# A change to a kernel

A Trainium2 kernel in raw Bass. Each change is traced through the code before it is run; then its result is given, and at the end why.

## The inputs

The reference program's inputs, by name, type and shape:

~~~text
x: float32 [50000, 128]
src: int32 [25000]
dst: int32 [25000]
edge_attr_64: float32 [25000, 64]
edge_weight: float32 [25000]
L0_gnn_W1: float32 [128, 128]
L0_gnn_b1: float32 [128]
L0_gnn_W2: float32 [128, 128]
L0_gnn_b2: float32 [128]
L1_gnn_Wqk: float32 [128, 128]
L1_gnn_bqk: float32 [128]
L1_gnn_Wv: float32 [128, 128]
L1_gnn_bv: float32 [128]
L1_gnn_Wo: float32 [128, 128]
L1_gnn_bo: float32 [128]
L1_gnn_gamma: float32 [128]
L1_gnn_beta: float32 [128]
L2_gnn_We1: float32 [320, 32]
L2_gnn_be1: float32 [32]
L2_gnn_We2: float32 [32, 128]
L2_gnn_be2: float32 [128]
L2_gnn_Wn1: float32 [256, 64]
L2_gnn_bn1: float32 [64]
L2_gnn_Wn2: float32 [64, 128]
L2_gnn_bn2: float32 [128]
L3_gnn_W: float32 [128, 128]
L3_gnn_b: float32 [128]
L3_gnn_gamma: float32 [128]
L3_gnn_beta: float32 [128]
~~~

## The kernel

This version passes the check below. Parts that the changes do not touch are left out, as marked.

~~~python
import math
from contextlib import ExitStack, contextmanager
import concourse.bass as bass
from concourse import mybir
F32 = mybir.dt.float32
BF16 = mybir.dt.bfloat16
F16 = mybir.dt.float16
I32 = mybir.dt.int32
ALU = mybir.AluOpType
ACT = mybir.ActivationFunctionType
AX_X = mybir.AxisListType.X
P = 128
D = 128
N = 50000
E = 25000
HEDGES = 10000
G = 4
NT = 200
# ... lines 19 to 21 left out
NHI, LO_BITS, NLO = 98, 9, 512
NN = NHI * NLO
# ... lines 24 to 30 left out
ZERO = 3200
XC = 2560
# ... lines 33 to 39 stand in the diff
K_LAST = K_EDGE + NT
# ... lines 41 to 49 left out
def pipeline(eng, n, parts, slots=2):
# ... lines 51 to 71 left out
def bounded(eng, count, *parts):
    with eng.Fori(0, count - 1, 2) as i:
        for part in parts:
            part(i, 0)
            part(i + 1, 1)
def bounded_from(eng, first, count, *parts):
    with eng.Fori(first, count - 1, 2) as i:
        for part in parts:
            part(i, 0)
            part(i + 1, 1)
# ... lines 82 to 114 left out
def build(nc, t, debug):
    root = ExitStack()
    with root:
# ... lines 118 to 123 stand in the diff
        sum_d = dram("sum_d", (NGE * P, G * P))
        src_d = dram("src_d", (EP,))
# ... lines 126 to 132 left out
        def sb(name, shape, dt=F32, ctx=root):
            return ctx.enter_context(nc.sbuf_tensor(f"{name}_{stage[0]}", shape, dt))
        def sem(name):
            return nc.alloc_semaphore(f"{name}_{stage[0]}")
# ... lines 137 to 141 left out
        K = sb("K", [P, K_COLS])
        ident = K[:, K_ID:K_ID + P]
        last_row = K[:, K_LAST:K_LAST + 1]
        edge_no = K[:, K_EDGE:K_EDGE + NT]
# ... lines 146 to 150 left out
        dstI = sb("dstI", [P, NT], I32)
# ... lines 152 to 155 left out
        ginv_dst = sb("ginv_dst", [P, NT])
        rg_dst = sb("rg_dst", [P, NT])
# ... lines 158 to 160 left out
        he_last = [sb("he_last0", [P, D]), sb("he_last1", [P, D])]
# ... lines 162 to 166 left out
        W = {n: sb("w_" + n, [P, D]) for n in
             ("W1", "W2", "Wvo", "We1a", "We1b", "We1c", "We2", "Wn1a", "Wn1b", "Wn2", "W3")}
        Wscore = sb("Wscore", [P, D + 1])
        urow = sb("urow", [1, 2 * TW])
        R = {n: sb("r_" + n, [P, D]) for n in ("b1", "b2", "bo", "bvo", "gamma", "beta", "bgamma", "bbeta", "b3")}
        C = {n: sb("c_" + n, [P, 1]) for n in ("be1", "be2", "bn1", "bqk", "bv")}
# ... lines 173 to 175 left out
        bank = [root.enter_context(nc.psum_tensor(f"bank{i}", [P, 512], F32)) for i in range(8)]
        passed = {n: sem("passed_" + n) for n in ("pool", "dve", "act", "pe", "sp")}
        def hold(name, eng, s, value):
            eng.wait_ge(s, value)
            eng.sem_inc(passed[name], 1)
        def rows_of(table, g, width, first=0):
# ... lines 182 to 222 left out
        def gather(pool, out, table, index, s):
            pool.indirect_dma_start(out=out, out_offset=None, in_=table,
                                    in_offset=bass.IndirectOffsetOnAxis(ap=index, axis=0)).then_inc(s, 16)
        def groups_of_low(eng):
            return eng.value_load(low_groups[0:1, 0:1], min_val=4, max_val=NGE)
        def steps_behind(eng):
            return eng.value_load(low_groups[0:1, 1:2], min_val=2, max_val=NH - 20)
        def pre_count(g, s, dmas):
            return (g - s) * (8 * dmas) + 16 * dmas
        with phase() as c:
# ... lines 233 to 235 left out
            rows = sb("rows", [NT // 2, 3, 2, P], I32, c)
            rowsF = sb("rowsF", [NT // 2, 4, 2, P], F32, c)
            wq, wv, wo, wqT, wvT = (sb(f"ld_{n}", [P, D], F32, c) for n in ("q", "v", "o", "qT", "vT"))
            tmpF, nextF = (sb(n, [P, NT], F32, c) for n in ("tmpF", "nextF"))
# ... lines 240 to 242 left out
            before = sb("before", [NT // 2, 2], I32, c)
# ... lines 244 to 248 left out
            deg = {n: sb("deg_" + n, [NHI, NLO], F32, c) for n in ("s", "h", "d")}
            a = {n: sb("a_" + n, [NHI, NLO], F32, c) for n in ("x", "y", "w", "root")}
# ... lines 251 to 258 stand in the diff
            mask = combine = sb("mask", [P, 2, G, G * P], F32, c)
# ... lines 260 to 271 left out
            add = sb("add", [P, 2, G, D], F32, c)
            junk = sb("junk", [P, G * P], F32, c)
            later = sb("later", [P, 3, G], F32, c)
# ... lines 275 to 286 stand in the diff
                    "loads", "zeroed", "zero_ready", "vec", "columns_ps", "columns_in", "weights_ps", "act_link", "rows_out",
                    "x_copied", "hot_ready", "lows_ready", "hot_used", "deg_ready", "root_ready", "totals_ready", "offsets_ps",
                    "meta_ready", "meta_out", "groups_ready", "cols_ready", "cols_ps", "set_up", "firsts_ready"))
            ms_in = [sem(f"ms_in{s}") for s in range(2)]
            q = [{n: sem(f"c{conv}_{n}") for n in (
# ... lines 292 to 295 left out
            er_in, bc_in, sums_out, sums_back, bcd_in, bcs_in = (
                [[sem(f"c{conv}_{n}{s}") for s in range(2)] for conv in range(2)]
                for n in ("er_in", "bc_in", "sums_out", "sums_back", "bcd_in", "bcs_in"))
            group_sums, he_bank, comb_bank, side = [bank[3], bank[4]], [bank[3], bank[4]], [bank[5], bank[6]], bank[7]
# ... lines 300 to 309 left out
            plan = [(wq[:, :], t["L1_gnn_Wqk"]), (wv[:, :], t["L1_gnn_Wv"]), (wo[:, :], t["L1_gnn_Wo"]),
# ... lines 311 to 321 left out
            plan += [(R[dst][:, :], t[n].partition_broadcast(P)) for dst, n in
                     (("b1", "L0_gnn_b1"), ("b2", "L0_gnn_b2"), ("bo", "L1_gnn_bo"), ("gamma", "L1_gnn_gamma"),
# ... lines 324 to 331 stand in the diff
            with nc.Block() as block:
                @block.sync
                def _(sp):
                    for dst, src in first_plan:
                        sp.dma_start(dst, src, allow_slow_non_contiguous=True).then_inc(first_loads, 16)
                    sp.dma_start(K0[:, :], t["consts"][:, K_COLS:K_COLS + Z_COLS]).then_inc(k0_in, 16)
                    for dst, src in plan[10:20]:
                        sp.dma_start(dst, src, allow_slow_non_contiguous=True).then_inc(loads, 16)
# ... lines 340 to 342 left out
                    for dst, src in plan[20:]:
                        sp.dma_start(dst, src, allow_slow_non_contiguous=True).then_inc(loads, 16)
                    sp.wait_ge(groups_ready, 1)
                    n = groups_of_low(sp)
                    sp.wait_ge(set_up, 1)
# ... lines 348 to 352 left out
                    def stages(conv):
# ... lines 354 to 365 left out
                        def load_back(g, s):
# ... lines 367 to 373 left out
                            sp.dma_start(bcs[:, s, :], src_d[bass.ds(g * (G * P), G * P)].partition_broadcast(P)).then_inc(
# ... lines 375 to 386 stand in the diff
                            store_sums(i - 2, 0)
# ... lines 388 to 391 left out
                        store_sums(n - 2, 0)
# ... lines 393 to 409 stand in the diff
                    nc.gpsimd.memset(base[:, :], math.e)
                    nc.gpsimd.memset(eps[:, :], EPS).then_inc(zero_ready, 1)
                    nc.gpsimd.memset(high_rows[:, :, :], 1.0).then_inc(zero_ready, 1)
                    nc.gpsimd.memset(carry[:, :, :, :], 0.0).then_inc(zero_ready, 1)
                    nc.gpsimd.memset(meta[:, :, :], 0.0).then_inc(zero_ready, 1)
                    pool.wait_ge(src_ready, 1)
                    def gathering(conv):
                        e = q[conv]
                        def gathers(g, s):
                            pool.wait_ge(e["h_ready"], g + 1)
                            nc.gpsimd.tensor_copy(ix[:, s, :], srcI[:, bass.ds(g * G, G)]).then_inc(e["ix_ready"], 1)
                            hold("pool", pool, e["ix_ready"], g + 1)
# ... lines 422 to 430 stand in the diff
                    pool.wait_ge(groups_ready, 1)
                    n = groups_of_low(pool)
                    pool.wait_ge(set_up, 1)
# ... lines 434 to 459 left out
                def _(pe):
                    pe.wait_ge(first_loads, 16 * len(first_plan))
# ... lines 462 to 466 left out
                    last.then_inc(columns_ps, 1)
# ... lines 468 to 486 stand in the diff
                    def sources(ready, b, of_low=False):
                        pe.wait_ge(hot_ready, ready)
                        pe.wait_ge(lows_ready, ready)
                        for j in range(G):
                            last = nc.tensor.matmul(bank[0][0:NHI, :], hot[:, b, j, 0:NHI], lows[:, b, j, :], start=False, stop=False,
                                                    skip_group_check=True)
                            if of_low:
                                last = nc.tensor.matmul(bank[1][0:NHI, :], hot[:, b, j, NHI:], lows[:, b, j, :], start=False,
                                                        stop=False, skip_group_check=True)
                        last.then_inc(hot_used, 1)
                    def destinations(ready, b):
                        pe.wait_ge(col_ready, ready)
                        for j in range(G):
                            last = nc.tensor.matmul(bank[2][0:NHI, :], hot[:, b, j, 0:NHI], lows[:, b, j, :], start=False, stop=False,
                                                    skip_group_check=True)
                        last.then_inc(col_used, 1)
                    def stages(conv):
# ... lines 504 to 507 left out
                        def sums(g, s):
# ... lines 509 to 516 left out
                            last.then_inc(e["sums_ps"], 1)
# ... lines 518 to 525 stand in the diff
                        if conv == 0:
                            bounded(pe, n, sums)
                        else:
# ... lines 529 to 534 stand in the diff
                            nc.tensor.matmul(side[:, D:D + 1], edge_cols[:, 1, :], ones[:, 0:1], start=True, stop=True)
                        nc.tensor.matmul(side[:, 0:D], edgesT[:, :, :].rearrange("p b r -> p (b r)"), weight[conv][:, :], start=True,
# ... lines 537 to 551 left out
                        def combined(g, s):
                            pe.wait_ge(e["he_ready"], g + 2)
                            pe.wait_ge(e["combine_ready"], g + 3)
                            pe.wait_ge(e["add_ready"], g + 1)
# ... lines 556 to 558 left out
                                                            he[:, s, k, :], start=k == 0, stop=k == j)
# ... lines 560 to 592 stand in the diff
                                last = nc.tensor.matmul(side[:, 256:256 + D],
# ... lines 594 to 600 stand in the diff
                    stages(0)
                    stages(1)
                @block.scalar
                def _(act):
                    act.preload_act_table(ACT.Sqrt)
                    act.sem_inc(q[0]["h_ready"], 2)
                    act.sem_inc(lows_ready, 3)
# ... lines 608 to 627 stand in the diff
                            last = nc.scalar.activation(lows[:, b, j, :], iota[:, :], ACT.Sign,
                                                        bias=split["ls"][:, bass.ds(at * G + j, 1)])
                        last.then_inc(lows_ready, 1)
                    def stages(conv):
# ... lines 632 to 636 left out
                        act.sem_inc(e["add_ready"], 2)
                        def relus(g, s):
                            if conv == 0:
                                signs(g * 2, 4, g, 5)
                                act.wait_ge(e["mixed"], g + 1)
                                nc.scalar.activation(root[:, s, :], tmp[:, s, 2, :], ACT.Sqrt, bias=eps[:, :],
                                                     scale=1.0 / D).then_inc(e["rooted"], 1)
                            act.wait_ge(e["scaled"], g + 1)
                            act.wait_ge(e["sums_ps"], g + 1)
                            if conv == 0:
                                for j in range(G):
                                    last = nc.scalar.activation(h[:, s, j, :], er[:, s, j, :], ACT.Relu, bias=nb[:, s, j:j + 1],
                                                                scale=rs[:, s, j:j + 1])
# ... lines 650 to 654 left out
                        def sums(g, s):
                            act.wait_ge(e["sums_ps"], g + 3)
                            hold("act", act, sums_out[conv][s], (g - s) * 8 + 16)
                            nc.scalar.activation(edgesT[:, 0, bass.ds(g, 1)], group_sums[s][:, 0:1], ACT.Copy)
# ... lines 659 to 664 stand in the diff
                            for j in range(G):
                                last = nc.scalar.activation(he[:, s, j, :], he_bank[j // 2][:, (j % 2) * TW:(j % 2) * TW + D], ACT.Copy,
                                                            scale=binv[:, s, j:j + 1])
                            last.then_inc(e["he_ready"], 1)
                        def additions(g, s):
                            act.wait_ge(e["comb_ps"], g + 3)
                            hold("act", act, e["landed"], g + 1)
                            if conv == 0:
                                last = nc.scalar.activation(add[:, s, :, :], comb_bank[s][:, :].rearrange("p (j f) -> p j f", j=G),
                                                            ACT.Copy)
                            else:
                                for j in range(G):
                                    last = nc.scalar.activation(add[:, s, j, :], comb_bank[s][:, j * P:(j + 1) * P], ACT.Copy,
# ... lines 678 to 684 stand in the diff
                                signed(g, s, 0)
                            additions(g, s)
# ... lines 687 to 700 stand in the diff
                def _(dve):
                    count = [0]
                    def link(ins):
                        count[0] += 1
                        ins.then_inc(vec, 1)
                        dve.wait_ge(vec, count[0])
# ... lines 707 to 714 left out
                    dve.sem_inc(col_ready, 3)
                    dve.wait_ge(first_loads, 16 * len(first_plan))
                    nc.vector.tensor_copy(rowsF[:, 0:3, :, :], rows[:, :, :, :]).then_inc(columns_in, 1)
                    dve.wait_ge(columns_ps, 1)
                    nc.vector.tensor_copy(srcI[:, :], columns[0]).then_inc(src_ready, 1)
# ... lines 720 to 741 left out
                    def halves(whole, hi, lo):
                        link(nc.vector.tensor_single_scalar(tmpI[:, :], whole[:, :], LO_BITS, ALU.arith_shift_right))
                        link(nc.vector.tensor_copy(split[hi][:, 0:NT], tmpI[:, :]))
                        link(nc.vector.tensor_single_scalar(tmpI[:, :], whole[:, :], NLO - 1, ALU.bitwise_and))
                        link(nc.vector.tensor_copy(split[lo][:, 0:NT], tmpI[:, :]))
# ... lines 747 to 751 left out
                    link(nc.vector.tensor_scalar(cnt[:, :], cnt[:, :], -5.0, float(NH), ALU.mult, ALU.add))
# ... lines 753 to 766 stand in the diff
                        link(nc.vector.tensor_copy(out_row[:, :], nextF[:, :]))
                        link(nc.vector.tensor_scalar(tmpF[:, :], dstF[:, 1:NT + 1], float(N), None, ALU.is_lt))
# ... lines 769 to 773 left out
                    def sources(k, b, at, free, of_low=False):
                        dve.wait_ge(hot_used, k + free)
                        for j in range(G):
                            for part, hi in enumerate(("hs", "hl") if of_low else ("hs",)):
                                last = nc.vector.tensor_scalar(hot[:, b, j, part * NHI:(part + 1) * NHI], iota[:, 0:NHI],
                                                               split[hi][:, bass.ds(at * G + j, 1)], None, ALU.is_equal)
                        last.then_inc(hot_ready, 1)
                    def destinations(k, b, free):
                        dve.wait_ge(col_used, k + free)
                        for j in range(G):
                            at = bass.ds(k * G + j, 1)
# ... lines 785 to 809 stand in the diff
                        dve.wait_ge(root_ready, 1)
                        link(nc.vector.reciprocal(a["root"][:, :], a["root"][:, :]))
                        link(nc.vector.tensor_tensor(a["w"][:, :], a["w"][:, :], a["root"][:, :], ALU.mult))
# ... lines 813 to 825 stand in the diff
                        link(nc.vector.tensor_copy(deg["d"][:, :], bank[2][0:NHI, :]))
                        link(nc.vector.memset(a["y"][:, :], 1.0))
                        link(nc.vector.tensor_tensor_scan(z, a["y"][:, :], deg["d"][:, :], 0.0, ALU.mult, ALU.add))
                        nc.vector.tensor_copy(totals[:, :], z[:, NLO - 1:NLO]).then_inc(totals_ready, 1)
# ... lines 830 to 838 left out
                        link(nc.vector.tensor_scalar(a["x"][:, :], node[:, :], float(N), None, ALU.is_lt))
                        link(nc.vector.tensor_scalar(a["y"][:, :], a["y"][:, :], -1.0, 1.0, ALU.mult, ALU.add))
# ... lines 841 to 847 stand in the diff
                    def stages(conv):
# ... lines 849 to 869 left out
                        def scales(g, s):
                            dve.wait_ge(e["rooted"], g + 1)
                            nc.vector.reciprocal(rs[:, s, :], root[:, s, :]).then_inc(e["inverted"], 1)
                            dve.wait_ge(e["inverted"], g + 1)
# ... lines 874 to 889 stand in the diff
# ... lines 890 to 907 left out
                            if conv == 0:
# ... lines 909 to 925 stand in the diff
# ... lines 926 to 929 left out
                            if conv == 0:
# ... lines 931 to 940 left out
                                nc.vector.tensor_tensor(later[:, 2, :], dump[:, :], now, ALU.subtract).then_inc(e["later_link"], 1)
# ... lines 942 to 958 left out
                        def inverted(g, s):
                            dve.wait_ge(e["he_ps"], g + 3)
                            for b in range(2):
                                last = nc.vector.tensor_tensor(
                                    binv[:, s, 2 * b:2 * b + 2], he_bank[b][:, D:D + TW + 1:TW],
                                    counts[:, bass.ds(g * G + 2 * b, 2)], ALU.add)
                            last.then_inc(e["count_link"], 1)
                            dve.wait_ge(e["count_link"], g + 1)
                            nc.vector.reciprocal(binv[:, s, :], binv[:, s, :]).then_inc(e["binv_ready"], 1)
# ... lines 968 to 977 stand in the diff
                                addressed(g - 1, 1 - s)
                            counted(g, s)
                            inverted(g, s)
# ... lines 981 to 983 left out
# ... lines 984 to 1008 stand in the diff
# ... lines 1009 to 1013 left out
        S = 4
# ... lines 1015 to 1618 left out
        with phase() as c:
# ... lines 1620 to 1622 left out
            B = 2 * G
# ... lines 1624 to 1968 left out
~~~

## The check

Each version is built for the chip and then run in the instruction-level simulator with its race detector on. The run must end, and the outputs must be finite and agree with the reference within bounds. A version can fail by a data race, a semaphore race, a deadlock, NaN or inf, wrong values, a read of memory that it has not written, or a refusal by the build. The simulator fills memory that was never written with NaN and refuses most reads of bytes that still belong to an earlier tile.

## Change 1, to the kernel above

~~~diff
--- before.py
+++ after.py
@@ -33,7 +33,7 @@
 TW = 132
 RW = 260
 EPS = 1e-5
-M_ONE, M_INDEX, M_GINV, M_Q, M_BARE, M_ROOT, M_DINV, M_CHIGH = range(8)
+M_ONE, M_INDEX, M_GINV, M_Q, M_BARE, M_ROOT = range(6)
 V_SUM, V_COUNT = 2 * D, 2 * D + 1
 K_ID = 0
 K_EDGE = K_ID + P
@@ -118,6 +118,7 @@
         def dram(name, shape):
             return nc.dram_tensor(name, shape, F32, kind="ExternalOutput" if debug else "Internal").ap()
         meta_d = dram("meta_d", (NN, 8))
+        dc_d = dram("dc_d", (NN, 2))
         sum1_d = dram("sum1_d", (ZERO * (NGE + 12), D))
         x1_d = dram("x1_d", (2 * XC * (NGE + 6), D))
         n_d = dram("n_d", (NN, XW))
@@ -251,8 +252,8 @@
             a["z"] = sb("a_z", [NHI, NLO + 1], F32, c)
             totals = sb("totals", [NHI, 1], F32, c)
             meta = sb("meta", [NHI, NLO, 8], F32, c)
-            low = sb("low", [P, NT], F32, c)
-            last_low = sb("last_low", [P, NT], F32, c)
+            low = ginv_dst
+            last_low = rg_dst
             bc, bcd, bcs = (sb(n, [P, 2, G * P], F32, c) for n in ("bc", "bcd", "bcs"))
             ix = sb("ix", [P, 2, G], I32, c)
             er, h = (sb(n, [P, 2, G, D], F32, c) for n in ("er", "h"))
@@ -275,12 +276,13 @@
             to = sb("to", [P, 2, G], I32, c)
             to_all = sb("to_all", [P, NT], I32, c)
             dump = sb("dump", [P, G], F32, c)
-            ms = sb("ms", [P, 2, G, 8], F32, c)
+            ms = sb("ms", [P, 2, G, 2], F32, c)
+            dc = sb("dc", [NHI, NLO, 2], F32, c)
             dinv = sb("dinv", [P, NT], F32, c)
             last_cols = sb("last_cols", [P, 2 * G], F32, c)
             weight = [W["W1"], W["W2"]]
-            first_loads, k0_in, src_ready, col_ready, col_used = (sem(n) for n in (
-                "first_loads", "k0_in", "src_ready", "col_ready", "col_used"))
+            first_loads, k0_in, src_ready, col_ready, col_used, low_in, dc_ready, dc_out = (sem(n) for n in (
+                "first_loads", "k0_in", "src_ready", "col_ready", "col_used", "low_in", "dc_ready", "dc_out"))
             loads, zeroed, zero_ready, vec, columns_ps, columns_in, weights_ps, act_link, rows_out, x_copied, \
                 hot_ready, lows_ready, hot_used, deg_ready, root_ready, totals_ready, offsets_ps, meta_ready, meta_out, \
                 groups_ready, cols_ready, cols_ps, set_up, firsts_ready = (sem(n) for n in (
@@ -324,8 +326,10 @@
                       ("beta", "L1_gnn_beta"), ("bgamma", "L3_gnn_gamma"), ("bbeta", "L3_gnn_beta"), ("b3", "L3_gnn_b"))]
             def pieces(ap, rows=4):
                 return ap.rearrange("(a b c) f -> b a (c f)", a=2, c=rows)
-            def clear(eng, first, count, rows=4):
-                eng.dma_start(pieces(sum1_d[bass.ds(first, count), :], rows), pieces(t["x"][N:N + count, :], rows)).then_inc(zeroed, 16)
+            def clear(eng, first, count, rows=5):
+                zeros = meta[0:80, 0:rows * (D // 8), :].rearrange("p l m -> p (l m)")
+                eng.dma_start(sum1_d[bass.ds(first, count), :].rearrange("(p b c) f -> p b (c f)", p=80, c=rows),
+                              zeros.unsqueeze(1).to_broadcast([80, count // (80 * rows), rows * D])).then_inc(zeroed, 16)
             def copy_x(eng, to_first, from_first, count):
                 eng.dma_start(pieces(x1_d[bass.ds(to_first, count), :]), pieces(t["x"][bass.ds(from_first, count), :])).then_inc(
                     x_copied, 16)
@@ -375,12 +379,15 @@
                                 bcs_in[conv][s], 16)
                         def behind(i, b):
                             if conv == 0:
-                                clear(sp, n * ZERO + (i * (ZERO // 5) + 6 * ZERO), ZERO // 5)
+                                clear(sp, n * ZERO + (i * (ZERO // 5) + 6 * ZERO), ZERO // 5, 4)
                             else:
                                 copy_x(sp, n * (2 * XC) + i * (2 * XC // 5), ((n * 5 + i) % NH) * (2 * XC // 5), 2 * XC // 5)
+                        if conv == 0:
+                            sp.wait_ge(zero_ready, 4)
                         load_bc(0, 0)
                         load_bc(1, 1)
                         if conv == 0:
+                            clear(sp, 4 * ZERO, ZERO)
                             clear(sp, 5 * ZERO, ZERO)
                         with sp.Fori(2, n - 1, 2) as i:
                             load_bc(i, 0)
@@ -393,17 +400,22 @@
                         store_sums(n - 1, 1)
                         bounded(sp, m, behind)
                         bounded_from(sp, 2, n, load_back)
-                        sp.wait_ge(meta_ready, conv + 1)
-                        sp.dma_start(meta_d.rearrange("(p l) m -> p (l m)", p=NHI),
-                                     meta[:, :, :].rearrange("p l m -> p (l m)")).then_inc(meta_out, 16)
-                        if conv == 0:
+                        if conv == 1:
+                            sp.wait_ge(meta_ready, 1)
+                            sp.dma_start(meta_d.rearrange("(p l) m -> p (l m)", p=NHI),
+                                         meta[:, :, :].rearrange("p l m -> p (l m)")).then_inc(meta_out, 16)
+                        else:
+                            sp.wait_ge(dc_ready, 1)
+                            sp.dma_start(dc_d.rearrange("(p l) m -> p (l m)", p=NHI),
+                                         dc[:, :, :].rearrange("p l m -> p (l m)")).then_inc(dc_out, 16)
                             sp.wait_ge(firsts_ready, 1)
                             sp.dma_start(first_d.rearrange("(a r p) -> r a p", a=2, p=P), firsts[:, :, :]).then_inc(rows_out, 16)
                     stages(0)
                     stages(1)
                     hold("sp", sp, zeroed, n * 16 + m * 16 + 96)
                     hold("sp", sp, x_copied, n * 16 + m * 16)
-                    sp.wait_ge(meta_out, 32)
+                    sp.wait_ge(meta_out, 16)
+                    sp.wait_ge(dc_out, 16)
                     sp.wait_ge(rows_out, 48)
                 @block.gpsimd
                 def _(pool):
@@ -422,9 +434,9 @@
                             for j in range(G):
                                 gather(pool, er[:, s, j, :], t["x"] if conv == 0 else sum1_d[0:NN + G * P, :], ix[:, s, j:j + 1], er_in[conv][s])
                             if conv == 1:
-                                pool.wait_ge(meta_out, 16)
+                                pool.wait_ge(dc_out, 16)
                                 for j in range(G):
-                                    gather(pool, ms[:, s, j, :], meta_d, ix[:, s, j:j + 1], ms_in[s])
+                                    gather(pool, ms[:, s, j, :], dc_d, ix[:, s, j:j + 1], ms_in[s])
                         return gathers
                     gathering(0)(0, 0)
                     gathering(0)(1, 1)
@@ -468,19 +480,21 @@
                     pe.wait_ge(cols_ready, 1)
                     nc.tensor.matmul(side[:, 300:301], ones, cnt[:, :], start=True, stop=True)
                     nc.tensor.matmul(side[:, 301:302], edge_cols[:, 0, :], ones[:, 0:1], start=True, stop=True).then_inc(cols_ps, 1)
-                    pe.wait_ge(loads, 16 * len(plan))
-                    nc.tensor.transpose(bank[4][:, 0:D], wq[:, :], ident)
-                    nc.tensor.transpose(bank[4][:, D:2 * D], wv[:, :], ident).then_inc(weights_ps, 1)
-                    pe.wait_ge(act_link, 1)
-                    nc.tensor.matmul(bank[5][:, 0:D], wqT[:, :], wqT[:, :], start=True, stop=True)
-                    nc.tensor.matmul(bank[5][:, D:D + 1], wqT[:, :], C["bqk"][:, :], start=True, stop=True)
-                    nc.tensor.matmul(bank[5][0:1, 256:256 + D], C["bqk"][:, :], wqT[:, :], start=True, stop=True)
-                    nc.tensor.matmul(bank[5][0:1, 256 + D:256 + D + 1], C["bqk"][:, :], C["bqk"][:, :], start=True, stop=True)
                     pe.wait_ge(groups_ready, 1)
-                    nc.tensor.matmul(bank[7][:, 0:D], wvT[:, :], wo[:, :], start=True, stop=True)
-                    nc.tensor.matmul(bank[7][:, D:2 * D], C["bv"][:, :].to_broadcast([P, P]), wo[:, :], start=True,
-                                     stop=True).then_inc(weights_ps, 1)
+                    def weight_products():
+                        nc.tensor.transpose(bank[5][:, 0:D], wq[:, :], ident)
+                        nc.tensor.transpose(bank[5][:, D:2 * D], wv[:, :], ident).then_inc(weights_ps, 1)
+                        pe.wait_ge(act_link, 1)
+                        nc.tensor.matmul(bank[6][:, 0:D], wqT[:, :], wqT[:, :], start=True, stop=True)
+                        nc.tensor.matmul(bank[6][:, D:D + 1], wqT[:, :], C["bqk"][:, :], start=True, stop=True)
+                        nc.tensor.matmul(bank[6][0:1, 256:256 + D], C["bqk"][:, :], wqT[:, :], start=True, stop=True)
+                        nc.tensor.matmul(bank[6][0:1, 256 + D:256 + D + 1], C["bqk"][:, :], C["bqk"][:, :], start=True, stop=True)
+                        nc.tensor.matmul(bank[5][:, 0:D], wvT[:, :], wo[:, :], start=True, stop=True)
+                        nc.tensor.matmul(bank[5][:, D:2 * D], C["bv"][:, :].to_broadcast([P, P]), wo[:, :], start=True,
+                                         stop=True).then_inc(weights_ps, 1)
                     n = groups_of_low(pe)
+                    pe.wait_ge(set_up, 1)
+                    m = steps_behind(pe)
                     pe.sem_inc(hot_used, 6)
                     pe.wait_ge(set_up, 1)
                     pe.sem_inc(col_used, 6)
@@ -518,8 +532,8 @@
                             if conv == 0:
                                 sources(g * 2 + 5, 5)
                         def counted_before(g, s):
-                            for k in range(3):
-                                destinations(g * 3 + (k + 1), 3 - s * 3 + k)
+                            for k in range(2):
+                                destinations(g * 2 + (k + 2), 4 - s * 2 + k)
                         def counted_and_sums(g, s):
                             counted_before(g, s)
                             sums(g, s)
@@ -529,6 +543,8 @@
                             sums(0, 0)
                             counted_and_sums(1, 1)
                             bounded_from(pe, 2, n, counted_and_sums)
+                        if conv == 0:
+                            pe.wait_ge(loads, 16 * len(plan))
                         pe.wait_ge(e["sums_in"], n + 2)
                         if conv == 0:
                             pe.wait_ge(cols_ready, 2)
@@ -560,33 +576,30 @@
                             last.then_inc(e["comb_ps"], 1)
                         def counted_first(g, s):
                             if conv == 0:
-                                sources(n * 2 + (g * 3 + 1), 3 - s * 3)
+                                sources(n * 2 + m + (g * 3 + 1), 3 - s * 3)
                             else:
-                                destinations(n * 3 + (g * 2 + 2), 2 - s * 2)
+                                destinations(n * 2 + (g * 3 + 1), 3 - s * 3)
                         def counted_rest(g, s):
-                            if conv == 0:
-                                sources(n * 2 + (g * 3 + 2), 4 - s * 3)
-                                sources(n * 2 + (g * 3 + 3), 5 - s * 3)
-                            else:
-                                destinations(n * 3 + (g * 2 + 3), 3 - s * 2)
+                            for k in range(1, 3):
+                                if conv == 0:
+                                    sources(n * 2 + m + (g * 3 + (k + 1)), 3 - s * 3 + k)
+                                else:
+                                    destinations(n * 2 + (g * 3 + (k + 1)), 3 - s * 3 + k)
                         def slot(g, s):
                             hyperedges(g, s)
                             counted_first(g, s)
                             combined(g, s)
                             counted_rest(g, s)
                         hyperedges(0, 0)
+                        if conv == 0:
+                            bounded(pe, m, lambda i, b: sources(n * 2 + (i + 4), b + 4))
                         combined(0, 0)
                         slot(1, 1)
                         bounded_from(pe, 2, n, slot)
                         counted_first(n, 0)
                         counted_rest(n, 0)
-                        m = steps_behind(pe)
-                        def behind(i, b):
-                            if conv == 0:
-                                sources(n * 5 + (i + 4), b)
-                            else:
-                                destinations(n * 5 + (i + 4), b)
-                        bounded(pe, m, behind)
+                        if conv == 1:
+                            bounded(pe, m, lambda i, b: destinations(n * 5 + (i + 4), b))
                         pe.wait_ge(e["last_cols_ready"], 1)
                         for s in range(2):
                             for k in range(G):
@@ -594,7 +607,10 @@
                                                         last_cols[:, s * G + k:s * G + k + 1].to_broadcast([P, P]), he[:, s, k, :],
                                                         start=s + k == 0, stop=s + k == G)
                         last.then_inc(e["last_ps"], 1)
-                        if conv == 1:
+                        if conv == 0:
+                            pe.wait_ge(e["add_ready"], n + 2)
+                            weight_products()
+                        else:
                             pe.wait_ge(totals_ready, 1)
                             nc.tensor.matmul(bank[0][0:NHI, 0:1], K0[0:NHI, Z_AFTER:Z_AFTER + NHI], totals[:, :], start=True,
                                              stop=True).then_inc(offsets_ps, 1)
@@ -608,20 +624,13 @@
                     for dst, src in plan[0:10]:
                         act.dma_start(dst, src, allow_slow_non_contiguous=True).then_inc(loads, 16)
                     act.wait_ge(first_loads, 16 * len(first_plan))
-                    for k in range(5):
-                        clear(act, k * ZERO, ZERO, 8)
-                    act.wait_ge(weights_ps, 1)
-                    nc.scalar.activation(wqT[:, :], bank[4][:, 0:D], ACT.Copy)
-                    nc.scalar.activation(wvT[:, :], bank[4][:, D:2 * D], ACT.Copy).then_inc(act_link, 1)
-                    act.wait_ge(weights_ps, 2)
-                    nc.scalar.activation(Wscore[:, :], bank[5][:, 0:D + 1], ACT.Copy)
-                    for j in range(2):
-                        nc.scalar.activation(urow[:, j * TW:j * TW + D + 1], bank[5][0:1, 256:256 + D + 1], ACT.Copy)
-                    nc.scalar.activation(W["Wvo"][:, :], bank[7][:, 0:D], ACT.Copy).then_inc(act_link, 1)
-                    act.wait_ge(zero_ready, 1)
+                    act.wait_ge(zero_ready, 4)
+                    for k in range(4):
+                        clear(act, k * ZERO, ZERO)
                     act.wait_ge(groups_ready, 1)
                     n = groups_of_low(act)
                     act.wait_ge(set_up, 1)
+                    m = steps_behind(act)
                     def signs(k, b, at, free):
                         hold("act", act, hot_used, k + free)
                         for j in range(G):
@@ -659,6 +668,8 @@
                             nc.scalar.activation(edgesT[:, 1, bass.ds(g, 1)], group_sums[s][:, G * P - 1:G * P], ACT.Copy)
                             nc.scalar.activation(sumT[:, s, :], group_sums[s][:, :], ACT.Copy).then_inc(e["sums_in"], 1)
                         lagged(act, n, relus, sums)
+                        if conv == 0:
+                            bounded(act, m, lambda i, b: signs(n * 2 + i, b + 4, n * 2 + i, 5))
                         def rows_of_edges(g, s):
                             act.wait_ge(e["binv_ready"], g + 1)
                             act.wait_ge(e["comb_ps"], g + 1)
@@ -678,7 +689,7 @@
                                                                 scale=dinv[:, bass.ds(g * G + j, 1)])
                             last.then_inc(e["add_ready"], 1)
                         def signed(g, s, k):
-                            signs(n * 2 + (g * 3 + k), s * 3 + k, n * 2 + (g * 3 + k), 1)
+                            signs(n * 2 + m + (g * 3 + k), s * 3 + k, n * 2 + m + (g * 3 + k), 1)
                         def slot(g, s):
                             rows_of_edges(g, s)
                             if conv == 0:
@@ -687,14 +698,26 @@
                             if conv == 0:
                                 signed(g, s, 1)
                                 signed(g, s, 2)
-                        bounded(act, n, slot)
+                        rows_of_edges(0, 0)
+                        additions(0, 0)
                         if conv == 0:
-                            m = steps_behind(act)
-                            def behind(i, b):
-                                signs(n * 5 + i, b, n * 5 + i, 5)
-                            bounded(act, m, behind)
+                            for k in range(3):
+                                signed(0, 0, k)
+                        slot(1, 1)
+                        bounded_from(act, 2, n, slot)
+                        if conv == 0:
+                            hold("act", act, hot_used, n * 5 + m + 6)
+                            nc.scalar.activation(a["y"][:, :], bank[1][0:NHI, :], ACT.Copy, scale=0.5).then_inc(low_in, 1)
                             act.wait_ge(deg_ready, 1)
                             nc.scalar.activation(a["root"][:, :], a["w"][:, :], ACT.Sqrt).then_inc(root_ready, 1)
+                            act.wait_ge(weights_ps, 1)
+                            nc.scalar.activation(wqT[:, :], bank[5][:, 0:D], ACT.Copy)
+                            nc.scalar.activation(wvT[:, :], bank[5][:, D:2 * D], ACT.Copy).then_inc(act_link, 1)
+                            act.wait_ge(weights_ps, 2)
+                            nc.scalar.activation(Wscore[:, :], bank[6][:, 0:D + 1], ACT.Copy)
+                            for j in range(2):
+                                nc.scalar.activation(urow[:, j * TW:j * TW + D + 1], bank[6][0:1, 256:256 + D + 1], ACT.Copy)
+                            nc.scalar.activation(W["Wvo"][:, :], bank[5][:, 0:D], ACT.Copy)
                     stages(0)
                     stages(1)
                 @block.vector
@@ -753,14 +776,15 @@
                     link(nc.vector.tensor_scalar(cnt[:, :], cnt[:, :], 2.0, None, ALU.max))
                     link(nc.vector.tensor_copy(low_groups[:, 1:2], cnt[:, :]))
                     dve.sem_inc(set_up, 1)
+                    m = steps_behind(dve)
                     def ends():
-                        link(nc.vector.tensor_scalar(tmpF[:, :], edge_no, float(NN), None, ALU.add))
-                        link(nc.vector.tensor_copy(dump[:, :], tmpF[:, 0:G]))
-                        halves(dstI, "hd", "ld")
                         link(nc.vector.tensor_tensor(seg_end[:, :], dstF[:, 1:NT + 1], nextF[:, :], ALU.not_equal))
                         link(nc.vector.tensor_scalar(last_low[:, :], dstF[:, 1:NT + 1], float(HEDGES - 1), None, ALU.is_equal))
                         link(nc.vector.tensor_tensor(last_low[:, :], last_low[:, :], seg_end[:, :], ALU.mult))
                     def places():
+                        halves(dstI, "hd", "ld")
+                        dve.wait_ge(weights_ps, 2)
+                        link(nc.vector.tensor_tensor(R["bvo"][:, :], bank[5][:, D:2 * D], R["bo"][:, :], ALU.add))
                         link(nc.vector.tensor_tensor(nextF[:, :], dstF[:, 1:NT + 1], tmpF[:, :], ALU.subtract))
                         link(nc.vector.tensor_tensor(nextF[:, :], nextF[:, :], seg_end[:, :], ALU.mult))
                         link(nc.vector.tensor_tensor(nextF[:, :], nextF[:, :], tmpF[:, :], ALU.add))
@@ -785,25 +809,25 @@
                             nc.vector.tensor_scalar(hot[:, b, j, 0:NHI], iota[:, 0:NHI], split["hd"][:, at], None, ALU.is_equal)
                             last = nc.vector.tensor_scalar(lows[:, b, j, :], iota[:, :], split["ld"][:, at], None, ALU.is_equal)
                         last.then_inc(col_ready, 1)
-                    def of_sources(m):
+                    def of_sources():
                         dve.wait_ge(hot_used, n * 5 + m + 6)
-                        for k, name in ((0, "s"), (1, "h")):
-                            link(nc.vector.tensor_copy(a["z"][:, 1:NLO + 1], bank[k][0:NHI, :]))
-                            link(nc.vector.tensor_scalar(a["z"][:, 0:1], a["z"][:, NLO:NLO + 1], -1.0, None, ALU.mult))
-                            link(nc.vector.tensor_tensor(deg[name][:, :], a["z"][:, 1:NLO + 1], a["z"][:, 0:NLO], ALU.subtract))
-                            link(nc.vector.tensor_scalar(deg[name][:, :], deg[name][:, :], 0.5, None, ALU.mult))
-                            if k == 1:
-                                link(nc.vector.tensor_tensor(deg["h"][:, :], deg["s"][:, :], deg["h"][:, :], ALU.subtract))
-                            else:
-                                nc.vector.tensor_scalar(a["w"][:, :], deg["s"][:, :], 1.0, None, ALU.add).then_inc(deg_ready, 1)
+                        link(nc.vector.tensor_scalar(a["z"][:, 1:NLO + 1], bank[0][0:NHI, :], 0.5, None, ALU.mult))
+                        link(nc.vector.tensor_scalar(a["z"][:, 0:1], a["z"][:, NLO:NLO + 1], -1.0, None, ALU.mult))
+                        link(nc.vector.tensor_tensor(deg["s"][:, :], a["z"][:, 1:NLO + 1], a["z"][:, 0:NLO], ALU.subtract))
+                        dve.wait_ge(low_in, 1)
+                        nc.vector.tensor_tensor(deg["h"][:, 0:1], a["y"][:, 0:1], a["y"][:, NLO - 1:NLO], ALU.add)
+                        link(nc.vector.tensor_tensor(deg["h"][:, 1:NLO], a["y"][:, 1:NLO], a["y"][:, 0:NLO - 1], ALU.subtract))
+                        link(nc.vector.tensor_tensor(deg["h"][:, :], deg["s"][:, :], deg["h"][:, :], ALU.subtract))
                         link(nc.vector.tensor_scalar(a["x"][:, :], deg["s"][:, :], 1.0, None, ALU.max))
                         link(nc.vector.reciprocal(a["x"][:, :], a["x"][:, :]))
                         link(nc.vector.tensor_scalar(a["y"][:, :], deg["s"][:, :], 1.0, None, ALU.min))
                         link(nc.vector.tensor_tensor(a["x"][:, :], a["x"][:, :], a["y"][:, :], ALU.mult))
+                        link(nc.vector.tensor_copy(dc[:, :, 0], a["x"][:, :]))
+                        nc.vector.tensor_tensor(dc[:, :, 1], a["x"][:, :], deg["h"][:, :], ALU.mult).then_inc(dc_ready, 1)
+                        nc.vector.tensor_scalar(a["w"][:, :], deg["s"][:, :], 1.0, None, ALU.add).then_inc(deg_ready, 1)
+                    def of_sources_behind():
                         dve.wait_ge(zero_ready, 4)
-                        link(nc.vector.tensor_copy(meta[:, :, M_DINV], a["x"][:, :]))
-                        nc.vector.tensor_tensor(meta[:, :, M_CHIGH], a["x"][:, :], deg["h"][:, :], ALU.mult).then_inc(meta_ready, 1)
-                    def of_sources_behind():
+                        dve.wait_ge(deg_ready, 1)
                         link(nc.vector.tensor_tensor(high_rows[0:NHI, :, :].rearrange("q j p -> q p j"),
                                                      a["x"][:, :].rearrange("q (p j) -> q p j", j=G),
                                                      deg["h"][:, :].rearrange("q (p j) -> q p j", j=G), ALU.mult))
@@ -813,13 +837,12 @@
                         link(nc.vector.tensor_tensor(a["w"][:, :], a["w"][:, :], a["root"][:, :], ALU.mult))
                         link(nc.vector.tensor_scalar(a["w"][:, :], a["w"][:, :], -0.5, 1.5, ALU.mult, ALU.add))
                         link(nc.vector.tensor_tensor(a["w"][:, :], a["w"][:, :], a["root"][:, :], ALU.mult))
-                        dve.wait_ge(meta_out, 16)
                         link(nc.vector.memset(meta[:, :, M_ONE], 1.0))
                         link(nc.vector.tensor_copy(meta[:, :, M_GINV], a["w"][:, :]))
                         link(nc.vector.scalar_tensor_tensor(out=meta[:, :, M_ROOT], in0=deg["s"][:, :], scalar=1.0, in1=a["w"][:, :],
                                                             op0=ALU.add, op1=ALU.mult))
                         link(nc.vector.tensor_tensor(a["w"][:, :], a["w"][:, :], a["w"][:, :], ALU.mult))
-                    def of_destinations(m):
+                    def of_destinations():
                         node = a["x"]
                         z = a["z"][:, 0:NLO]
                         dve.wait_ge(col_used, n * 5 + m + 6)
@@ -841,7 +864,7 @@
                         link(nc.vector.tensor_tensor(a["x"][:, :], a["x"][:, :], a["y"][:, :], ALU.mult))
                         link(nc.vector.tensor_copy(meta[:, :, M_BARE], a["x"][:, :]))
                         nc.vector.tensor_tensor(meta[:, :, M_Q], a["w"][:, :], a["x"][:, :], ALU.mult).then_inc(meta_ready, 1)
-                        dve.wait_ge(meta_ready, 2)
+                        dve.wait_ge(meta_ready, 1)
                         for k, (one, other) in enumerate(((M_Q, M_Q), (M_Q, M_BARE), (M_Q, M_BARE), (M_BARE, M_BARE))):
                             link(nc.vector.scalar_tensor_tensor(out=a["y"][:, :], in0=meta[:, :, one], scalar=1.0, in1=meta[:, :, other],
                                                                 op0=ALU.mult, op1=ALU.mult, accum_out=node_sums[:, k:k + 1]))
@@ -874,16 +897,16 @@
                             nc.vector.tensor_tensor(nb[:, s, :], neg[:, s, :], rs[:, s, :], ALU.mult).then_inc(e["scaled"], 1)
                         def first_sums(g, s):
                             dve.wait_ge(ms_in[s], pre_count(g, s, G))
-                            nc.vector.tensor_copy(dinv[:, bass.ds(g * G, G)], ms[:, s, :, M_DINV])
+                            nc.vector.tensor_copy(dinv[:, bass.ds(g * G, G)], ms[:, s, :, 0])
                             for j in range(G):
                                 last = nc.vector.scalar_tensor_tensor(
-                                    out=er[:, s, j, :], in0=er[:, s, j, :], scalar=ms[:, s, j, M_DINV:M_DINV + 1],
+                                    out=er[:, s, j, :], in0=er[:, s, j, :], scalar=ms[:, s, j, 0:1],
                                     in1=R["b1"][:, :], op0=ALU.mult, op1=ALU.add)
                             last.then_inc(e["row_link"], 1)
                             dve.wait_ge(e["row_link"], g + 1)
                             for j in range(G):
                                 last = nc.vector.scalar_tensor_tensor(
-                                    out=er[:, s, j, :], in0=he_last[0][:, :], scalar=ms[:, s, j, M_CHIGH:M_CHIGH + 1],
+                                    out=er[:, s, j, :], in0=he_last[0][:, :], scalar=ms[:, s, j, 1:2],
                                     in1=er[:, s, j, :], op0=ALU.mult, op1=ALU.add)
                             last.then_inc(e["scaled"], 1)
                         def masks(g, s):
@@ -909,17 +932,16 @@
                                 dve.wait_ge(e["mask_ready"], g + 3)
                                 nc.vector.tensor_copy(counts[:, bass.ds(g * G, G)], in_group[:, s, :]).then_inc(e["counted"], 1)
                             else:
-                                for k in range(3):
-                                    destinations(g * 3 + k, s * 3 + k, 1)
+                                for k in range(2):
+                                    destinations(g * 2 + k, s * 2 + k + 2, 3)
                         bounded(dve, n, masks)
                         if conv == 0:
                             dve.wait_ge(e["counted"], n)
                             link(nc.vector.tensor_scalar(edge_cols[:, 1, 0:NGE], counts[:, 0:NT:G], first_row, None, ALU.mult))
                             link(nc.vector.tensor_scalar(edge_cols[:, 1, 64:64 + NGE], counts[:, G - 1:NT:G], last_row, None, ALU.mult))
-                            dve.wait_ge(act_link, 2)
-                            link(nc.vector.tensor_tensor(R["bvo"][:, :], side[:, D:2 * D], R["bo"][:, :], ALU.add))
                             dve.sem_inc(cols_ready, 1)
-                            ends()
+                            link(nc.vector.tensor_scalar(tmpF[:, :], edge_no, float(NN), None, ALU.add))
+                            link(nc.vector.tensor_copy(dump[:, :], tmpF[:, 0:G]))
                         def mixing(g, s):
                             dve.wait_ge(bcs_in[conv][s], pre_count(g, s, 1))
                             dve.wait_ge(e["comb_ps"], g + 1)
@@ -968,10 +990,10 @@
                         def counted(g, s):
                             if conv == 0:
                                 for k in range(3):
-                                    sources(n * 2 + (g * 3 + k), s * 3 + k, n * 2 + (g * 3 + k), 1)
+                                    sources(n * 2 + m + (g * 3 + k), s * 3 + k, n * 2 + m + (g * 3 + k), 1)
                             else:
-                                for k in range(2):
-                                    destinations(n * 3 + (g * 2 + k), s * 2 + k, 3)
+                                for k in range(3):
+                                    destinations(n * 2 + (g * 3 + k), s * 3 + k, 1)
                         def slot(g, s):
                             reached(g, s)
                             if conv == 0:
@@ -984,25 +1006,29 @@
                         width = D + 1 if conv == 0 else D
                         nc.vector.tensor_copy(across[:, 0:width], side[:, 0:width]).then_inc(e["across_in"], 1)
                         reached(0, 0)
-                        counted(0, 0)
-                        inverted(0, 0)
+                        if conv == 0:
+                            bounded(dve, m, lambda i, b: sources(n * 2 + i, b + 4, n * 2 + i, 5))
+                            counted(0, 0)
+                            inverted(0, 0)
+                        else:
+                            inverted(0, 0)
+                            counted(0, 0)
                         mixing(1, 1)
                         slot(1, 1)
                         bounded_from(dve, 2, n, lambda g, s: (mixing(g, s), slot(g, s)))
                         if conv == 0:
                             addressed(n - 1, 1)
-                        m = steps_behind(dve)
                         def behind(i, b):
-                            if conv == 0:
-                                sources(n * 5 + i, b, n * 5 + i, 5)
-                            else:
-                                destinations(n * 5 + i, b, 5)
-                        bounded(dve, m, behind)
+                            destinations(n * 5 + i, b, 5)
+                        if conv == 1:
+                            bounded(dve, m, behind)
+                        if conv == 0:
+                            ends()
                         nc.vector.tensor_copy(last_cols[:, :], last_low[:, bass.ds((n - 2) * G, 2 * G)]).then_inc(e["last_cols_ready"], 1)
                         if conv == 0:
-                            of_sources(m)
+                            of_sources()
                         else:
-                            of_destinations(m)
+                            of_destinations()
                         dve.wait_ge(e["last_ps"], 1)
                         nc.vector.tensor_copy(he_last[conv][:, :], side[:, 256:256 + D]).then_inc(e["last_in"], 1)
                         dve.wait_ge(e["last_in"], 1)
~~~

### Trace

1. Hunks in order.
- `M_DINV`, `M_CHIGH` go; new DRAM `dc_d` (NN, 2).
- `low`, `last_low` become aliases of `ginv_dst`, `rg_dst`.
- `ms` shrinks to 2 columns; new `dc`; new semaphores `low_in`, `dc_ready`, `dc_out`.
- `clear` reads zeros from `meta[0:80, ...]` and increments `zeroed`.
- SP: waits `zero_ready` 4, takes over the clear at `4 * ZERO`; stores `dc` in conv 0, `meta` in conv 1 only.
- Pool gathers `ms` from `dc_d` after `dc_out` 16.
- PE: `weight_products` moves to the end of conv 0, on banks 5 and 6; the `loads` wait moves; `sources` and `destinations` are renumbered; m source steps come before the slots.
- ACT: four clears; weight copies move to the end of conv 0; a copy of bank 1 into `a["y"]`; the second `act_link` increment goes.
- DVE: `halves(dstI)` and `bvo` move to `places`; `ends` moves later; `of_sources` is rewritten; the `meta_out` 16 wait goes.

2. Shapes of `clear`. With rows 5 and count 3200, b = 3200 / 400 = 8, and the source row is 80 × 8 = 640 = 5 × 128 floats. With rows 4 and count 640, b = 640 / 320 = 2, and the row is 64 × 8 = 512. Both sides agree. Only the source repeats elements, which the Trainium skill, "DMA: Bandwidth & Descriptors", allows. The fixed clears were five on ACT and one on SP; they are now four and two, so the 96 in `n * 16 + m * 16 + 96` still holds. The fourth `zero_ready` increment rides on the memset of `meta`, and both issuers wait for 4.

3. Source slots in conv 0. PE adds 6 to `hot_used`, so a wait for k + free means that steps 0 to k + free − 7 are consumed.
- Early steps k = 2n + i use slot b + 4 with free 5, so step k − 2 is consumed. For i ≥ 2 that is the slot's previous user. At i = 0 the previous user of slot 4 is step 2n − 2 by `signs(g * 2, 4, g, 5)`. At i = 1 slot 5 was last used at `sources(g * 2 + 5, 5)`, step 2n − 1, and the wait 2n + 6 covers it.
- PE waits for 2n + i + 4, which is the ACT preload of 3 plus k + 1 producer steps.
- Slot steps are K = 2n + m + 3g + k, slot 3s + k, free 1, so step K − 6 is consumed. For g = 0 slots 0 to 2 are untouched by the early steps. For g = 1, k = 1, slot 4 is rewritten at K = 2n + m + 4, which needs step 2n + m − 2; with m even, as `bounded` requires, that is the last early step on slot 4. For k = 2 the needed step 2n + m − 1 is the last one on slot 5.
- PE at g waits 2n + m + 3g + 1, that is step 2n + m + 3(g − 1), slot 3 − 3s, matching producer group g − 1. The total stays 5n + m.

4. Can the early steps deadlock? PE runs `hyperedges(0, 0)`, then the m steps. ACT signs them right after `lagged`, DVE after `reached(0, 0)`. DVE `counted(0, 0)` needs at most 2n + m + 3 on `hot_used`, met inside the m steps. `inverted(0, 0)` follows, then ACT `rows_of_edges(0, 0)`, PE `combined(0, 0)`, ACT `additions(0, 0)` and `signed(0, 0, k)`, which PE needs only in `slot(1, 1)`. No cycle appears among printed waits; the body of `hyperedges` is left out.

5. Destination slots in conv 1. First phase: K = 2g + k, slot 2s + k + 2, free 3, so step K − 4, the same slot, is consumed. PE waits 2g + k + 2, step 2(g − 1) + k, slot 4 − 2s + k = 2(1 − s) + k + 2. PE covers groups up to n − 2 there; the consumer of group n − 1 stands in left-out lines after `cols_ready`. Second phase: K = 2n + 3g + k, free 1. Slot 2 at K = 2n + 2 needs 2n − 4, its last user. Slots 3, 4, 5 at K = 2n + 3, 2n + 4, 2n + 5 need 2n − 3, 2n − 2, 2n − 1, again their last users. The trailing steps on slots 0 and 1 need step 5n − 2 or later, beyond 5n − 6 and 5n − 5.

6. Banks 5 and 6 are `comb_bank`. PE waits `add_ready` n + 2, the preload 2 plus n additions, before the transposes. The matmuls into bank 5 follow `act_link` 1, attached to the `wvT` copy. Each `start=True` matmul is a group of its own, so cleared bits lose no sum.

7. Who reads bank 5 after `weights_ps` reaches 2? ACT waits for 2, makes three copies out of bank 6, then `activation(W["Wvo"], bank[5][:, 0:D])`. DVE in `places` has `dve.wait_ge(weights_ps, 2)` and then `tensor_tensor(R["bvo"], bank[5][:, D:2 * D], ...)`. The old code separated this pair, then on bank 7, by `dve.wait_ge(act_link, 2)`, fed by the increment on the `Wvo` copy. The diff removes both the wait and the increment. The `Wvo` copy now increments nothing, and `link` orders DVE only with itself. The call of `places` is left out; the only printed guard in its body is `weights_ps`. Both reads span all 128 partitions of bank 5. The Trainium skill, "PSUM — Partial Sum Buffer", states that a ScalarE read with a VectorE read on one bank and quadrant collides even on disjoint columns. This pair is a bank conflict without order.

8. Do the clears finish reading `meta` before DVE writes it? Clears read `meta[0:80, 0:80, :]` and signal only `zeroed`. `of_sources_behind` writes `meta[:, :, M_ONE]` after waits on `zero_ready`, `deg_ready` and `root_ready`; no printed DVE line waits on `zeroed`, and the printed hold on it is at the end of SP. An indirect order through a wait before the scatter into `sum1_d` may lie in left-out lines, so this stays undecided.

9. `a["y"]` and `dc`. ACT writes `a["y"]` after `hot_used` 5n + m + 6 and DVE reads it after `low_in`. ACT reads bank 1 while DVE reads bank 0, different banks. The halved differences equal the old values: column 0 is y0 + y511, as z0 = −z512 gave. `dc[:, :, 0]` is linked before the write that increments `dc_ready`. The read of `a["w"]` on DVE now follows `deg_ready` 1. `meta_ready` has one increment, and both waits are for 1.

10. Aliases and moved blocks. `ends` links its last write before the `last_cols` copy. `tmpF` is still set after the masks. `halves(dstI)` writes only `tmpI` and `split`. The uses of `ginv_dst` and `rg_dst` are left out. `dc` adds 4096 bytes per partition while `low`, `last_low` and `ms` give back 1600 + 192; the total cannot be formed.

11. Weighing. The slot arithmetic, shapes and counts close. The ACT and DVE reads of bank 5 in step 7 lost their only printed ordering and rank first. The `meta` reads against DVE writes in step 8 are a possible second fault of the same class. The forecast is a data race at the end of conv 0.

Verdict before the run: it fails with a data race (chance of passing: 27 in 100).

### Result

The version failed with a data race.

~~~text
PsumBankConflict: PSUM bank conflict (core 0): Activation READ(bank5) and the earlier DVE READ(bank5) both use PSUM bank 5, partitions 0-31, and nothing orders them: the earlier instruction is DVE instruction #667 and engine Activation is only synchronized with DVE instructions through #661.
Prior Instruction I-4038 : DVE TensorTensor wait:S[weights_ps_1]>=2 out=[dt.float32@r_bvo_0_set:[[128, 128], [1, 128]]] in=[dt.float32@bank5_set+128:[[512, 128], [1, 128]], dt.float32@r_bo_0_set:[[128, 128], [1, 128]]] op=AluOpType.add  update:S[vec_1]++1
Current Instruction I-2608 : ACT Activation out=[dt.float32@w_Wvo_0_set:[[128, 128], [1, 128]]] in=[dt.float32@bank5_set:[[512, 128], [1, 128]], 0, 1, 0] func=ActivationFunctionType.Copy 
~~~

## Trying a fix

Step 7 found this fault. The message pairs its two reads of bank 5: DVE #667, the `r_bvo` TensorTensor, and the Activation into `w_Wvo`. ACT had synchronized only through DVE #661. A repair must restore the completion count of `act_link`. The unguarded `meta` overwrite of step 8 lost its wait likewise and gets one on `zeroed`.

~~~diff
--- before.py
+++ after.py
@@ -718,5 +718,5 @@
                             for j in range(2):
                                 nc.scalar.activation(urow[:, j * TW:j * TW + D + 1], bank[6][0:1, 256:256 + D + 1], ACT.Copy)
-                            nc.scalar.activation(W["Wvo"][:, :], bank[5][:, 0:D], ACT.Copy)
+                            nc.scalar.activation(W["Wvo"][:, :], bank[5][:, 0:D], ACT.Copy).then_inc(act_link, 1)
                     stages(0)
                     stages(1)
@@ -784,5 +784,5 @@
                     def places():
                         halves(dstI, "hd", "ld")
-                        dve.wait_ge(weights_ps, 2)
+                        dve.wait_ge(act_link, 2)
                         link(nc.vector.tensor_tensor(R["bvo"][:, :], bank[5][:, D:2 * D], R["bo"][:, :], ALU.add))
                         link(nc.vector.tensor_tensor(nextF[:, :], dstF[:, 1:NT + 1], tmpF[:, :], ALU.subtract))
@@ -838,4 +838,5 @@
                         link(nc.vector.tensor_scalar(a["w"][:, :], a["w"][:, :], -0.5, 1.5, ALU.mult, ALU.add))
                         link(nc.vector.tensor_tensor(a["w"][:, :], a["w"][:, :], a["root"][:, :], ALU.mult))
+                        dve.wait_ge(zeroed, n * 16 + m * 16 + 96)
                         link(nc.vector.memset(meta[:, :, M_ONE], 1.0))
                         link(nc.vector.tensor_copy(meta[:, :, M_GINV], a["w"][:, :]))
~~~

`act_link` 2 follows ACT's last read of bank 5, and ACT itself waited for `weights_ps` 2, so the DVE read is ordered after both. The message shows ACT at its copy while synchronized with DVE only through #661, so the copy does not seem to need the `bvo` read, #667. The `zeroed` total is SP's own. It would deadlock only if a clear depended on later DVE work, which the counts make unlikely. Left-out lines may hide another fault. Chance of passing: 77 in 100.

The patched version passed the check.

The run confirms the patched version passes the check; it was not run on a chip. The two `act_link` lines cure the fault; the DVE read now also comes after the copies out of bank 6, which ACT issues before the `Wvo` copy. "A repair must restore the completion count of `act_link`" is too strict: an order the other way, with ACT waiting for the DVE read, would also separate the reads. "lost its wait likewise" is false: `meta_out` 16 guarded the removed `meta` store, not the clears. "unguarded" guesses at left-out lines; no run tested the `zeroed` wait alone, and it may add more order than needed.

## Why change 1 failed

The rule comes from the Trainium skill, "PSUM — Partial Sum Buffer": two engines on one bank and quadrant need an order, even for two reads of disjoint columns. In the original kernel the pair read bank 7 (`side`), kept apart by the `act_link` increment and wait.

A chip would be harmed when the reads overlap: that page reports a collision error and mostly wrong data for colliding readers.

The trace in hindsight. Step 7 decided it; it rested on the left-out call of `places` adding no order, which the message confirms.

Steps 3 to 5 leaned partly on left-out code: m being even, the body of `hyperedges`, the consumer of group n − 1. The patched version keeps those lines unchanged. The second suspicion, the `meta` clears against DVE writes in step 8, stays open: no run reported it, and the patched version orders the pair with the wait on `zeroed`, so its pass does not show whether left-out lines already did. The aliases and the space total of step 10 passed as well.

To carry over. When PSUM evacuations move and two engines come to wait on the same matmul semaphore, check whether they access the same bank and quadrant; disjoint columns do not separate them, so one access must be ordered after the other has completed, by a direct wait or through a chain of waits.
